# Gram-matrix attention over channels, then a routed expert feed-forward block

A Trainium2 kernel in raw Bass, and a series of changes to it. Each change is traced through the code, then its result is given.

The kernel normalizes each batch in groups of 512 tokens, builds a Gram matrix of the channels on TensorE, turns it into mixing weights, and adds the normalized mixture to the residual. It then normalizes again, runs a shared feed-forward chunk per group, and routes tokens to experts through a scratch tensor in HBM. One Python table, `schedule`, lists steps by place; every engine walks the places in the same order and runs the steps that it has a handler for. Semaphores order the engines, most of them counted per group, and those in the opening list start at `OPEN` = 4. Many matmul operands are split into a high part and a low part, with the low part made by subtracting the high one.

## The inputs

The reference program's inputs, by name, type and shape:

~~~text
L0_attn_x: float32 [4, 2048, 256]
L0_attn_Wqk: float32 [256, 256]
L0_attn_Wv: float32 [256, 256]
L0_attn_Wo: float32 [256, 256]
L0_attn_tau: float32 [16, 1, 1]
L0_ffn_ln_g: float32 [256]
L0_ffn_ln_b: float32 [256]
L0_ffn_Wr: float32 [256, 7]
L0_ffn_W1: float32 [7, 256, 1024]
L0_ffn_W3: float32 [7, 256, 1024]
L0_ffn_W2: float32 [7, 1024, 256]
L0_ffn_W1s: float32 [256, 1024]
L0_ffn_W3s: float32 [256, 1024]
L0_ffn_W2s: float32 [1024, 256]
~~~

## The kernel

This version passes the check below. Parts that the changes do not touch are left out, as marked.

~~~python
from contextlib import ExitStack
import numpy as np
import concourse.bass as bass
from concourse import mybir
ALU = mybir.AluOpType
ACT = mybir.ActivationFunctionType
AX = mybir.AxisListType
F32 = mybir.dt.float32
F32R = mybir.dt.float32r
BF16 = mybir.dt.bfloat16
I32 = mybir.dt.int32
U32 = mybir.dt.uint32
P = 128
EPS = 1e-5
BIG = 3.0e38
OPEN = 4
TOP_K = 2
NOMINAL_TOKENS = 4 * 512
class Chain:
    def __init__(self, eng, sem, base):
        self.eng, self.sem, self.base, self.n = eng, sem, base, 0
    def step(self, ins):
        self.n += 1
        ins.then_inc(self.sem, 1)
    def settle(self):
        self.eng.wait_ge(self.sem, self.base + self.n)
    def link(self, ins):
        self.step(ins)
        self.settle()
def sandwich_kernel(nc, x_in, Wqk, Wv, Wo, tau, ln_g, ln_b, Wr, W1, W3, W2, W1s, W3s, W2s, x_turned, out):
    B, N, D = x_in.shape
    T = B * N
    H = tau.shape[0]
    DH = D // H
    KC = D // P
    HB = P // DH
    F = W1s.shape[1]
    FM = F // P
    E = Wr.shape[1]
    CAP = -(-int(NOMINAL_TOKENS * TOP_K * 5) // (4 * E))
    GT = 4
    GW = GT * P
    NT = T // P
    NG = T // GW
    GB = N // GW
    TB = N // P
    ST = -(-CAP // P)
    LASTW = CAP - (ST - 1) * P
    HELD = 2
    FIRST = NG - HELD
    HALF = ST // 2
    UW = D + 2
    TOK, GAP = D, D + 1
    SENT = 2 * GT * 16
    ROOM = ST * P
    SPARE = 3
    CLEAR = 4
    SENT_ROWS = 32 * SPARE * P
# ... lines 59 to 62 left out
    x2_d = nc.dram_tensor("x2_scratch", (T, D), F32, kind="Internal").ap()
    sent_d = nc.dram_tensor("sent_scratch", (SENT_ROWS + 2 * GT * 2 * P, UW), F32, kind="Internal").ap()
    sent_t = sent_d[0:SENT_ROWS, :].rearrange("(r p k) w -> p r (k w)", p=P, k=SPARE)
    y_d = nc.dram_tensor("y_scratch", (T + SPARE * P, D), F32, kind="Internal").ap()
    x2_t = x2_d.rearrange("(g t p) d -> g p t d", p=P, t=GT)
    y_t = y_d[0:T, :].rearrange("(g t p) d -> g p t d", p=P, t=GT)
    hT_d = nc.dram_tensor("hT_scratch", (NG, P, KC * GW), F32, kind="Internal").ap()
# ... lines 70 to 73 left out
    NZERO = HELD * GT + SPARE
    y_zero = y_d[FIRST * GW:T + SPARE * P, :].rearrange("(t p) d -> t p d", p=P)
    with ExitStack() as ctx:
        def sb(name, shape, dt=F32):
            return ctx.enter_context(nc.sbuf_tensor("sb_" + name, shape, dt))
        def sem(name):
            return ctx.enter_context(nc.semaphore(name))
        bank = [ctx.enter_context(nc.psum_tensor(f"bank{i}", [P, 512], F32)) for i in range(8)]
# ... lines 82 to 138 left out
        TX, TY = 6, 6
# ... lines 140 to 204 left out
        wvT_ok = sem("wvT_ok")
        x_in_s = [sem(f"x_in{i}") for i in range(2)]
        a_chain = sem("a_chain")
        a_var = sem("a_var")
        a_rstd = sem("a_rstd")
        xn_ok = sem("xn_ok")
        xhi_ok = sem("xhi_ok")
        xlo_ok = sem("xlo_ok")
        xT_in = [sem(f"xT_in{i}") for i in range(GB)]
        xthi_ok = sem("xthi_ok")
        xtlo_ok = sem("xtlo_ok")
        g_done = sem("g_done")
        m_chain = sem("m_chain")
# ... lines 218 to 292 left out
        NCONST = 21
        H_LOADS = 16 * (GB - 1)
        MA, MP, MD = 6, 6, 5
        PIECES = 6
# ... lines 297 to 303 left out
        def shared_chunk(b, j, wide=False):
            c = Chunk(b * GB + j, (j + HELD) % 2, 0, [P] * GT, b * H_LOADS + 16 * j, PIECES, wide=wide)
            c.stored = b * (8 * GB) + 16 * (j // 2)
            return c
# ... lines 308 to 313 left out
        def held_chunk(h):
            return Chunk(FIRST + 2 * E + h, h % 2, 0, [P] * GT, (B - 1) * H_LOADS + 16 * (GB - HELD + h),
                         (E + 2) * PIECES, wide=True)
        def first_chunks():
            cs = [shared_chunk(n // GB, n % GB, n >= FIRST - 2) for n in range(FIRST)]
            return list(zip([None] + cs[:-1], cs, cs[1:] + [expert_chunk(0, 0, 1)]))
        def routed_chunks(eng, body):
# ... lines 321 to 326 left out
            body(expert_chunk(E - 1, 0, 1), expert_chunk(E - 1, 1, 1), held_chunk(0))
        def held_chunks(body, between=lambda place: None):
            seq = [expert_chunk(E - 1, 1, 1)] + [held_chunk(h) for h in range(HELD)] + [None]
            for h in range(HELD):
                body(seq[h], seq[h + 1], seq[h + 2], lambda place: between(2 * FM * h + place))
        def stored(s):
            return sum((n + HELD) % 2 == s for n in range(FIRST))
        NCH = NG + 2 * E
        def piece(j, wset, stage):
            if j < 4:
                return wup_hi[wset][:, j // 2, j % 2, :], wup_lo[wset][:, j // 2, j % 2, :], stage[j % 3]
            m0 = (j - 4) * (FM // 2)
            return (wdn_hi[wset][:, m0:m0 + FM // 2, :], wdn_lo[wset][:, m0:m0 + FM // 2, :],
                    stage[j % 3].rearrange("p (m d) -> p m d", d=D))
        LAST0 = 10
        BESIDE = min((2 * FM * HELD - LAST0) // 2, NG - 1)
        LAST_AT = [LAST0 + 2 * (g * (2 * FM * HELD - LAST0) // (2 * BESIDE)) for g in range(BESIDE)]
        PLACES = 2 * FM * GB
        BEFORE = 56
        END = 2 * FM * FIRST
        schedule = [[] for _ in range(BEFORE + END)]
        def put(b, origin, q, names):
            for name, at in names:
                schedule[BEFORE + origin + at].append((name, b, q))
        X_STEPS = (("x_stats", 0), ("x_norm", 3), ("x_high", 4), ("x_part", 5), ("x_gram", 7))
        T_STEPS = (("x_turned", (13, 16, 18, 20)), ("x_keep", (16, 18, 21, 23)), ("x_low", (17, 19, 22, 24)))
        M_STEPS = ("m_gram", "m_turn", "m_sym", "m_times_wqk", "m_keep_t", "m_dots", "m_keep_s", "m_diag", "m_rowdiag",
                   "m_logits", "m_exp", "m_softmax", "m_times_wo", "m_keep_n", "m_times_wv", "m_high", "m_low")
        X_FIRST_AT = (("x_stats", (8, 9, 11, 13)), ("x_norm", (10, 12, 14, 15)), ("x_gram", (10, 12, 14, 15)),
                      ("x_turned", (14, 14, 14, 15)), ("x_keep", (16, 18, 24, 26)), ("x_low", (19, 20, 34, 34)))
        M_FIRST_AT = (20, 22, 23, 24, 25, 26, 27, 28, 30, 31, 32, 33, 34, 35, 36, 36, 37)
        M_AT_PLACES = (0, 1, 1, 2, 2, 3, 3, 4, 5, 5, 6, 7, 8, 8, 9, 9, 10)
        O_STEPS = (("o_mix", 0), ("o_stats", 1), ("o_norm", 3), ("o_apply", 3), ("o_add", 5), ("u_stats", 7),
                   ("u_norm", 9), ("u_turn0", 11), ("u_turn1", 12), ("u_route", 14), ("u_copy", 15))
        O_NAMES = [name for name, _ in O_STEPS]
        R_NAMES = ("r_top", "r_next", "u_count", "u_slot", "u_place")
        def put_routing(b, origin, pairs, firsts):
            for pair in range(2):
                put(b, origin, pair, zip(R_NAMES, pairs[pair]))
            for q in range(GB):
                put(b, origin, q, [(f"u_send{t}", firsts[q] + t) for t in range(GT)])
        for name, places in X_FIRST_AT:
            for q, at in enumerate(places):
                put(0, -BEFORE, q, [(name, at)])
        put(0, -BEFORE, 0, zip(M_STEPS, M_FIRST_AT))
        put(0, -BEFORE, 0, [("scale_taus", 25)])
        for j, at in enumerate((17, 19, 19, 29, 33, 34)):
            put(0, -BEFORE, j, [("w_first", at)])
        for j, at in enumerate((19, 24, 24, 34, 38, 38)):
            put(0, -BEFORE, j, [("w_first_low", at)])
        for j, at in ((3, 21), (4, 22), (5, 23)):
            put(0, -BEFORE, j, [("w_load", at)])
        for k, at in enumerate((21, 23, 24, 31, 42, 46, 50, 54)):
            put(0, -BEFORE, k, [("clear", at)])
        put(0, -BEFORE, 0, [("silu_ready", 38)])
        for q, places in enumerate(((-14, -13, -12, -12, -11, -10, -8, -7, -6, 1, 2),
                                    (-13, -4, -3, -3, -1, 0, 2, 4, 5, 7, 8),
                                    (-9, 0, 2, 2, 4, 6, 8, 9, 10, 12, 13),
                                    (5, 7, 9, 9, 11, 12, 14, 15, 16, 18, 19))):
            put(0, 0, q, zip(O_NAMES, places))
        put(0, 0, 0, [("h_first", -5)])
        put_routing(0, 0, ((8, 8, 11, 11, 12), (21, 23, 26, 27, 28)), (13, 17, 33, 37))
        X_AT, MIX_AT = (None, 14, 72, 131), (None, 46, 105, 164)
        for b in range(1, B):
            put(b, X_AT[b] - 8 if b > 1 else 0, 0, [("x_first", 0)])
            for q in range(GB):
                put(b, X_AT[b] + 4 * q, q, X_STEPS)
                put(b, X_AT[b], q, [(name, places[q]) for name, places in T_STEPS])
# ... lines 395 to 403 left out
        put(B - 1, 0, 0, [("indices", 200)])
        def o_bank(b, q):
            return 2 if isinstance(b, int) and b == 0 and q == 1 else 4
        WEIGHTS_AT = (1, 3, 5, 7, 9, 11)
        LOW_BEHIND = 2
        def opens(b, q):
            return b == 0 and q == 0
        def attend(steps, place):
            for name, b, q in schedule[BEFORE + place]:
                if name in steps:
                    steps[name](b, q)
        CLEARS = 32 // CLEAR
        block = ctx.enter_context(nc.Block())
        @block.sync
        def _(sp):
            for k in range(2):
                sp.dma_start(x2[:, k, :, :], x_t[k]).then_inc(xres_in[k], 16)
            for opened in (hT_ok, g_done, o_ok, m_act, lno_ok, x2_ok, *x2_out, u_ok, ut_ps, lg_ps,
                           lg_ok, r_slot, r_read, xhi_ok, xlo_ok, xn_ok, b_ps, ht_ps, h_out, act_ok, silu_ok, alo_ok, dn_done,
                           y_sb, *y_out):
                sp.sem_inc(opened, OPEN)
            def load_piece(w, j, up, dn, stage):
                if not (isinstance(w, int) and w == 0 and j < 3):
                    sp.wait_ge(w_lo, w * PIECES + (j - 2))
                    sp.sem_inc(sp_go, 1)
                if j < 4:
                    src = up[j // 2][(j % 2) * P:(j % 2 + 1) * P, :]
                    dst = stage[j % 3]
                else:
                    half = FM // 2
                    src = dn.rearrange("(m p) d -> p m d", p=P)[:, (j - 4) * half:(j - 3) * half, :]
                    dst = stage[j % 3].rearrange("p (m d) -> p m d", d=D)
                sp.dma_start(dst, src).then_inc(stage_in[j % 3], 16)
            def load_x(b, q):
                sp.dma_start(xin[:, q % 2, :, :], x_t[b * GB + q]).then_inc(x_in_s[q % 2], 16)
            def load_turned(b, q):
                if b == 0 and q < 2:
                    return
                if b > 0 and q > 1:
                    sp.wait_ge(xtlo_ok, b * GB + (q - 1))
                    sp.sem_inc(sp_go, 1)
                sp.wait_ge(xn_ok, OPEN + b * GB + (q % 2 + 3))
                sp.sem_inc(sp_go, 1)
                sp.dma_start(turned_at(b, q), xT_t[b][:, :, q * GW:(q + 1) * GW]).then_inc(xT_in[q], 16)
            def first_x(b, q):
# ... lines 449 to 452 left out
            def next_x(b, q):
                if b > 0 and q < 2:
                    sp.wait_ge(xn_ok, OPEN + b * GB + (q + 1))
                    sp.sem_inc(sp_go, 1)
                    load_x(b, q + 2)
            def load_res(b, q):
# ... lines 459 to 461 left out
                sp.sem_inc(sp_go, 1)
                sp.dma_start(x2[:, q % 2, :, :], x_t[b * GB + q]).then_inc(xres_in[q % 2], 16)
            def first_res(b, q):
                if b > 0:
                    for k in range(2):
                        load_res(b, k)
            def store_x2(b, q):
                sp.wait_ge(x2_ok, OPEN + b * GB + (q + 1))
                sp.sem_inc(sp_go, 1)
                sp.dma_start(x2_t[b * GB + q], x2[:, q % 2, :, :]).then_inc(x2_out[q % 2], 16)
            def next_res(b, q):
                if q < 2:
                    load_res(b, q + 2)
# ... lines 475 to 492 left out
            def w_load(b, j):
                load_piece(0, j, [W1s, W3s], W2s, stage_first)
            steps = {"x_turned": load_turned, "x_first": first_x, "x_norm": next_x, "m_dots": first_res, "u_stats": store_x2, "u_turn0": next_res,
                     "u_turn1": store_h, "clear": clear, "w_load": w_load, "w_next": w_next}
            def load_h(b, j):
                n = b * GB + j
                sp.wait_ge(h_out, OPEN + b * H_LOADS + 16 * j)
                sp.sem_inc(sp_go, 1)
                sp.wait_ge(hlo_ok, n)
                sp.sem_inc(sp_go, 1)
                if j == 1:
                    sp.wait_ge(lg_ps, OPEN + b * GB + 1)
                    sp.sem_inc(sp_go, 1)
                sp.dma_start(flat_h(hfull), hT_d[n]).then_inc(h_in, 16)
            def store_y(b, j):
                sp.wait_ge(y_sb, OPEN + b * GB + (j + 1))
                sp.sem_inc(sp_go, 1)
                k = (j + HELD) % 2
                sp.dma_start(y_t[b * GB + j], ysb[:, k, :, :]).then_inc(y_out[k], 16)
            def weight(dst, src, done):
                sp.dma_start(dst if dst is tsb else dst[:, :, :],
                             src.rearrange("(k p) n -> p k n", p=P)).then_inc(done, 16)
            for k in range(2):
                sp.sem_inc(x_in_s[k], 16)
# ... lines 517 to 527 left out
            with nc.allow_non_contiguous_dma(reason="vectors of 256 values"):
                for dst, src in ((gcol, ln_g), (bcol, ln_b)):
                    sp.dma_start(dst[:, :], src.rearrange("(k p) -> p k", p=P)).then_inc(vec_in, 16)
                for h in range(HB):
                    src = tau.rearrange("(k h) a b -> (a b) h k", h=HB)[:, h, :]
                    sp.dma_start(taus[h * DH:(h + 1) * DH, :], src.broadcast_to([DH, KC])).then_inc(tau_in, 16)
            sp.wait_ge(const_ok, NCONST)
            for place in range(-BEFORE, 0):
                attend(steps, place)
            def shared_places(n):
                b, j = n // GB, n % GB
                for place in range(2 * FM):
                    if place == (6 if n == 0 else 2) and j < GB - 1 and n + 1 < FIRST:
                        load_h(b, j + 1)
                    if place == 6 and n > 0:
                        store_y(*divmod(n - 1, GB))
                    attend(steps, 2 * FM * n + place)
            for n in range(FIRST):
                shared_places(n)
# ... lines 547 to 552 left out
            def load_held(h):
                sp.wait_ge(hlo_ok, held_chunk(h).n)
                sp.dma_start(flat_h(hfull), hT_d[FIRST + h]).then_inc(h_in, 16)
            load_held(0)
            for j in range(PIECES):
# ... lines 558 to 565 left out
            for k in range(TX):
                sp.dma_start(last_x[k], last_view(x2_d, k)).then_inc(t_x[k], 16)
            sp.wait_ge(w_lo, PIECES * (E + 2))
            for k in range(2):
                sp.wait_ge(added[k], 16 * HALF * E)
# ... lines 571 to 586 left out
        def _(pool):
            v = nc.gpsimd
            n_const = [0]
            def made(ins, settle=False):
                n_const[0] += 1
                ins.then_inc(const_ok, 1)
                if settle:
                    pool.wait_ge(const_ok, n_const[0])
# ... lines 595 to 619 left out
                                 pattern=[[P, KC], [-1, D]], channel_multiplier=1))
            made(v.affine_select(out=headmask[:, :, :], in_=headmask[:, :, :], compare_op=ALU.is_ge, fill=0.0,
                                 base=0, pattern=[[-DH, HB], [0, DH]], channel_multiplier=1), True)
            made(v.affine_select(out=headmask[:, :, :], in_=headmask[:, :, :], compare_op=ALU.is_ge, fill=0.0,
                                 base=DH - 1, pattern=[[DH, HB], [0, DH]], channel_multiplier=-1))
            assert n_const[0] == NCONST
            def x_rstd(b, q):
                pool.wait_ge(a_var, b * GB + (q + 1))
                v.tensor_tensor(rstdX[:, q % 2, :], veX[:, q, :], mhalf[:, :], ALU.pow).then_inc(a_rstd, 1)
            def o_rstd(b, q):
                pool.wait_ge(b_var, b * GB + (q + 1))
                v.tensor_tensor(rstdB[:, :], veB[:, :], mhalf[:, :], ALU.pow).then_inc(b_rstd, 1)
            def u_rstd(b, q):
                pool.wait_ge(b_var2, b * GB + (q + 1))
                v.tensor_tensor(rstd2[:, :], ve2[:, :], mhalf[:, :], ALU.pow).then_inc(b_rstd2, 1)
            def u_send(t):
                def step(b, q):
                    if t == 0:
                        pool.wait_ge(r_slot, OPEN + b * 2 + (q // 2 + 1))
                        if isinstance(b, int) and b == 0 and q == 0:
                            for k in range(2):
                                pool.wait_ge(none_in[k], 16 * CLEARS // 2)
                        if q > 1:
                            pool.wait_ge(sent[q - 2], b * SENT + SENT)
                        else:
                            pool.wait_ge(sent[q + 2], b * SENT)
                        pool.sem_inc(pool_go, 1)
                    for c in range(2):
                        pool.indirect_dma_start(sent_d, bass.IndirectOffsetOnAxis(ap=sendto[:, q, t, c:c + 1], axis=0),
                                                u[q][:, t, :], None).then_inc(sent[q], 16)
                return step
            steps = {"x_stats": x_rstd, "o_stats": o_rstd, "u_stats": u_rstd,
                     "u_send0": u_send(0), "u_send1": u_send(1), "u_send2": u_send(2), "u_send3": u_send(3)}
            for place in range(-BEFORE, END):
                attend(steps, place)
            def gather(e, part):
                if not (isinstance(e, int) and e == 0):
                    pool.wait_ge(gathered[part], e * (16 * HALF))
                pool.sem_inc(pool_go, 1)
# ... lines 659 to 680 left out
            def release(e, part):
                if not (isinstance(e, int) and e == 0):
                    pool.wait_ge(added[part], e * (16 * HALF))
                pool.sem_inc(ysb_free[part], 1)
# ... lines 685 to 730 left out
                pool.wait_ge(t_var, g + 1)
                v.tensor_tensor(t_scale[g % 3], veA[:, :], mhalf[:, :], ALU.pow).then_inc(t_rstd, 1)
        @block.scalar
        def _(act_e):
            s = nc.scalar
            def x_high(b, q):
                act_e.wait_ge(xn_ok, OPEN + b * GB + (q + 1))
                act_e.wait_ge(g_done, OPEN + b * GB + q - 1)
                s.activation(xx[q % 2][:, :, 0, :], xnorm[q % 2][:, :, :], ACT.Copy).then_inc(xhi_ok, 1)
            def x_keep(b, q):
                cols = slice(q * GW, (q + 1) * GW)
                act_e.wait_ge(xT_in[q], 16 * (b + 1))
                act_e.wait_ge(o_ok, OPEN + (b - 1) * GB + (q + 1))
                s.activation(xT_hi[:, :, cols], turned_at(b, q), ACT.Copy).then_inc(xthi_ok, 1)
            def m_step(dst, src, ready, count, func=ACT.Copy):
                def step(b, q):
                    act_e.wait_ge(ready, b * (MP if ready is m_pe else MD) + count)
                    s.activation(dst, src, func).then_inc(m_act, 1)
                return step
            def m_gram(b, q):
                act_e.wait_ge(g_done, OPEN + b * GB + GB)
                act_e.wait_ge(x2_ok, OPEN + b * GB)
                if b == 0:
                    s.activation(gf[:, 0, :], bank[4][:, 0:D], ACT.Copy).then_inc(m_act, 1)
# ... lines 755 to 757 left out
            def keep_s(b, q):
                act_e.wait_ge(lg_ps, OPEN + b * GB)
                act_e.wait_ge(h_out, OPEN + b * H_LOADS)
                m_step(hr[:, 0, 0:KC * P], bank[6][:, 0:KC * P], m_pe, 3)(b, q)
            def o_apply(b, q):
                act_e.wait_ge(b_nb, b * GB + (q + 1))
                act_e.wait_ge(x2_ok, OPEN + b * GB + q)
                for t in range(GT):
                    ins = s.activation(ln_o[:, t, :], bank[o_bank(b, q) + t // 2][:, (t % 2) * D:(t % 2 + 1) * D],
# ... lines 767 to 771 left out
                def step(b, q):
                    if opens(b, q) and k == 1:
                        return
                    act_e.wait_ge(ut_ps, OPEN + b * (2 * GB) + (2 * q + k + 1))
                    act_e.wait_ge(lg_ps, OPEN + b * GB + q)
                    if b == 0 and q == 0:
                        act_e.wait_ge(vec_in, 48)
                    if q == 0:
                        act_e.wait_ge(hlo_ok, b * GB)
                    else:
                        act_e.wait_ge(h_out, OPEN + b * H_LOADS + 16 * (q - 1))
                    if opens(b, q):
                        s.activation(h_hi[:, shared_chunk(0, 0).slot, 0, :], bank[6][:, :], ACT.Identity,
                                     scale=gcol[:, 0:1], bias=bcol[:, 0:1]).then_inc(first_hi, 1)
                    s.activation((hfull if q == 0 else hr)[:, k, :], bank[6 + k][:, :], ACT.Identity,
                                 scale=gcol[:, k:k + 1], bias=bcol[:, k:k + 1]).then_inc(hT_ok, 1)
# ... lines 788 to 821 left out
            def high(c, m):
                act_e.wait_ge(act_ok, OPEN + c.n * FM + (m + 1))
                act_e.wait_ge(dn_done, OPEN + c.n * FM + (m - 3))
                s.activation(act_hi[:, m % 4, 0:c.w], act[:, m % 2, 0:c.w], ACT.Copy).then_inc(ahi_ok, 1)
# ... lines 826 to 864 left out
            def h_first(b, q):
                slot = shared_chunk(0, 0).slot
                act_e.wait_ge(hT_ok, OPEN + 2)
                s.activation(h_hi[:, slot, 1, :], hfull[:, 1, :], ACT.Copy).then_inc(hhi_ok, 1)
            def silu_ready(b, q):
                act_e.wait_ge(const_ok, NCONST)
                s.activation(nothing[:, :], ones[:, 0:1], ACT.Silu)
# ... lines 872 to 878 left out
            def body_and_weights(prev, c, nxt):
                def weights(place):
                    if place in WEIGHTS_AT and c.slot == 1:
                        high_piece(c.expert + 2, WEIGHTS_AT.index(place), 1 - c.wset, stage_later)
                body(prev, c, nxt, weights)
            routed_chunks(act_e, body_and_weights)
            def last_norm(g, half):
                if half == 0:
                    act_e.wait_ge(t_nb, g + 1)
# ... lines 888 to 893 left out
            def last_pass(place):
                at = place - place % 2 - 2
                if at in LAST_AT:
                    last_norm(LAST_AT.index(at), place % 2)
# ... lines 898 to 904 left out
        def _(pe):
            t_ = nc.tensor
            def three(o, a_hi, a_lo, b_hi, b_lo, start, stop):
                t_.matmul(o, a_lo, b_hi, start=start, stop=False, skip_group_check=True)
                t_.matmul(o, a_hi, b_lo, start=False, stop=False, skip_group_check=True)
                return t_.matmul(o, a_hi, b_hi, start=False, stop=stop, skip_group_check=True)
            def x_gram(b, q):
                if b == 0:
                    pe.wait_ge(xn_ok, OPEN + (q + 1))
                else:
                    pe.wait_ge(xlo_ok, OPEN + (b - 1) * GB + (q + 1))
                if q == 0:
                    pe.wait_ge(lno_ok, OPEN + b * GB)
                for t in range(GT):
                    for k in range(KC):
                        if b == 0:
                            a, o, c = xnorm[q % 2][:, t, :], k * P, D
                        else:
                            a, o, c = xx[q % 2][:, t, :, :].rearrange("p h d -> p (h d)"), k * P, 2 * D
                        ins = t_.matmul(bank[4 + k][:, o:c], a[:, k * P:(k + 1) * P], a[:, o:c],
                                        start=(q == 0 and t == 0), stop=(q == GB - 1 and t == GT - 1))
                ins.then_inc(g_done, 1)
            def m_turn(b, q):
# ... lines 928 to 936 left out
                o = 0 if b == 0 else D
                t_.transpose(bank[6][:, o:o + P], gf[:, 0, P:D], ident[:, :]).then_inc(m_pe, 1)
            def m_times_wqk(b, q):
                if b == 0:
                    pe.wait_ge(const_in, 32)
                    pe.wait_ge(m_chain, 1)
                else:
                    pe.wait_ge(m_dve, b * MD + 1)
                for c in (1, 0):
                    if b == 0 and c == 0:
# ... lines 947 to 958 left out
            def m_rowdiag(b, q):
                pe.wait_ge(m_dve, b * MD + 2)
                t_.matmul(bank[5][:, 0:KC * P], ones[:, :], hr[:, 0, KC * P:2 * KC * P],
                          start=True, stop=True).then_inc(m_pe, 1)
# ... lines 963 to 1003 left out
                def step(b, q):
                    if opens(b, q):
                        first_turn(k)
                        return
                    if k == 0:
                        pe.wait_ge(u_ok, OPEN + b * GB + (q + 1))
                        pe.wait_ge(hT_ok, OPEN + b * (2 * GB) + 2 * q)
                        if q == GB - 1:
                            pe.wait_ge(r_read, OPEN + b * 2 + 1)
                    else:
                        pe.wait_ge(lg_ok, OPEN + b * GB + q)
                    for t in range(GT):
                        ins = t_.transpose(bank[6 + k][:, t * P:(t + 1) * P], u[q][:, t, k * P:(k + 1) * P], ident[:, :])
                    ins.then_inc(ut_ps, 1)
# ... lines 1018 to 1051 left out
                    pe.wait_ge(hf_ok, c.x * 2 + k)
                for t, w in enumerate(c.widths):
                    ins = t_.transpose(bank[7][:, t * P:t * P + w], rows[0:w, c.slot, t, k * P:(k + 1) * P],
                                       ident[0:w, 0:w])
                ins.then_inc(ht_ps, 1)
            def up(c, m, first_wide):
                opening = isinstance(c.n, int) and c.n == 0 and m == 0
                if opening:
                    pe.wait_ge(first_lo, 1)
                    pe.wait_ge(w_lo, 4)
                elif m == 0:
                    pe.wait_ge(hlo_ok, c.n + 1)
                    pe.wait_ge(w_lo, c.opening)
                back = 1 if c.wide and not (first_wide and m == 0) else 0
                for which, freed, full in ((0, silu_ok, a_ps), (1, act_ok, b_ps)):
                    o = bank[(4 if c.wide and m % 2 else 0) + which][:, 0:c.w]
                    pe.wait_ge(freed, OPEN + c.n * FM + (m - back))
                    for k in range(KC):
                        if opening and k == 1:
                            pe.wait_ge(hlo_ok, 1)
                        wh = wup_hi[c.wset][:, which, k, m * P:(m + 1) * P]
                        wl = wup_lo[c.wset][:, which, k, m * P:(m + 1) * P]
                        ins = three(o, wh, wl, h_hi[:, c.slot, k, 0:c.w], h_lo[:, c.slot, k, 0:c.w],
                                    k == 0, k == KC - 1)
                    ins.then_inc(full, 1)
            def down(c, m):
                pe.wait_ge(alo_ok, OPEN + c.n * FM + (m + 1))
                if m == 0:
                    pe.wait_ge(y_sb, OPEN + c.n)
                    if isinstance(c.n, int) and c.n == 0:
                        pe.wait_ge(lno_ok, OPEN + 2)
                        pe.wait_ge(w_lo, c.opening)
                for t, w in enumerate(c.widths):
                    cols = slice(t * P, t * P + w)
                    ins = three(bank[2 + t // 2][0:w, (t % 2) * D:(t % 2 + 1) * D],
                                act_hi[:, m % 4, cols], act_lo[:, m % 4, cols],
                                wdn_hi[c.wset][:, m, :], wdn_lo[c.wset][:, m, :],
                                m == 0 and t % 2 == 0, m == FM - 1)
                ins.then_inc(dn_done, 1)
            def body(prev, c, nxt, between=lambda place: None):
                first_wide = c.wide and prev is not None and not prev.wide
                for m in range(FM):
# ... lines 1094 to 1096 left out
                        turn(nxt, m - 4)
                    if m >= 2:
                        down(c, m - 2)
                    elif prev is not None:
                        down(prev, m + FM - 2)
                    between(2 * m + 1)
            pe.wait_ge(const_ok, NCONST)
            pe.wait_ge(wv_in, 16)
            for k in range(KC):
                for c in range(KC):
                    ins = t_.matmul(bank[6][:, k * D:(k + 1) * D], tsb[:, c, k * P:(k + 1) * P], center[:, c, :],
                                    start=(c == 0), stop=(c == KC - 1))
            ins.then_inc(wvT_ps, 1)
            def keep_clock(step, n):
                def paced(b, q):
                    step(b, q)
                    for _ in range(n.get((b, q), 0)):
                        t_.matmul(bank[0][:, 0:P], onesb[:, :], onesb[:, :], start=True, stop=True)
# ... lines 1115 to 1129 left out
        def _(dve):
            v = nc.vector
            SQ = float(np.sqrt(np.float32(N)))
            def stats(ch, src, st_, mv_, between=lambda t: None):
                for t in range(GT):
                    between(t)
                    ins = v.bn_stats(st_[:, t, :], src(t))
                ch.link(ins)
                dve.sem_inc(dve_go, 1)
                for t in range(GT):
                    ins = v.bn_aggr(mv_[:, t, :], st_[:, t, :])
                ch.link(ins)
            def x_from(b, q):
                return x2[:, q, :, :] if b == 0 and q < 2 else xin[:, q % 2, :, :]
            def x_stats(b, q):
                if b == 0 and q < 2:
                    dve.wait_ge(xres_in[q], 16)
                else:
                    dve.wait_ge(x_in_s[q % 2], b * (8 * GB) + 16 * (q // 2 + 1))
                ch = Chain(dve, a_chain, (b * GB + q) * 2)
                x = x_from(b, q)
                stats(ch, lambda t: x[:, t, :], stX[:, q % 2, :, :], mvX[:, q % 2, :, :])
                v.tensor_scalar(veX[:, q, :], mvX[:, q % 2, :, 1], EPS, None, ALU.add).then_inc(a_var, 1)
            def x_norm(b, q):
                g = b * GB + q
                dve.wait_ge(a_rstd, g + 1)
                if g < GB + 2:
                    dve.wait_ge(g_done, OPEN + g - 1)
                else:
                    dve.wait_ge(xhi_ok, OPEN + g - GB - 1)
                    dve.wait_ge(xlo_ok, OPEN + g - GB - 1)
                for t in range(GT):
                    ins = v.tensor_scalar(xnorm[q % 2][:, t, :], x_from(b, q)[:, t, :], mvX[:, q % 2, t, 0:1],
                                          rstdX[:, q % 2, t:t + 1],
                                          ALU.subtract, ALU.mult)
                ins.then_inc(xn_ok, 1)
            def x_low(b, q):
                cols = slice(q * GW, (q + 1) * GW)
                dve.wait_ge(xthi_ok, b * GB + (q + 1))
                v.tensor_tensor(xT_lo[:, :, cols], turned_at(b, q), xT_hi[:, :, cols].bitcast(F32),
                                ALU.subtract).then_inc(xtlo_ok, 1)
            M_AT = {"turn": 0, "logits": 1, "softmax": 6}
            M_STEPS = 9
# ... lines 1173 to 1185 left out
            def m_sym(b, q):
                dve.wait_ge(m_chain, b * M_STEPS + 1)
                dve.wait_ge(m_pe, b * MP + 1)
                if b == 0:
                    v.tensor_copy(gf[:, 1, 0:P], bank[6][:, 0:P]).then_inc(m_dve, 1)
                    return
                v.tensor_tensor(gflat, gflat, bank[6][:, :], ALU.add).then_inc(m_dve, 1)
            def m_diag(b, q):
                dve.wait_ge(m_act, OPEN + b * MA + 3)
# ... lines 1195 to 1198 left out
            def m_logits(b, q):
# ... lines 1200 to 1211 left out
                for k in range(KC):
                    ins = v.tensor_scalar(lc[:, k, :], lc[:, k, :], small[:, 1, k:k + 1], None, ALU.subtract)
                ins.then_inc(m_dve, 1)
            def m_softmax(b, q):
                ch = Chain(dve, m_chain, b * M_STEPS + M_AT["softmax"])
# ... lines 1217 to 1222 left out
                for k in range(KC):
                    own = lc[:, k, :].rearrange("p (a e) -> p a e", a=1).broadcast_to([P, HB, DH])
                    ins = v.tensor_tensor(sD[:, k, :].rearrange("p (h e) -> p h e", e=DH), headmask[:, :, :],
                                          own, ALU.mult)
                ins.then_inc(m_dve, 1)
            def m_low(b, q):
                flat = lambda t: t.rearrange("p k d -> p (k d)")
                dve.wait_ge(m_act, OPEN + b * MA + 6)
                v.tensor_tensor(flat(m_lo[:, :, :]), bank[4][:, :], flat(m_hi[:, :, :]).bitcast(F32),
                                ALU.subtract).then_inc(m_dve, 1)
            def o_stats(b, q):
                ch = Chain(dve, b_chain, (b * GB + q) * 2)
                def half(t):
                    if opens(b, q) and t == 0:
                        dve.wait_ge(o_half, 1)
                    if t == (GT // 2 if opens(b, q) else 0):
                        dve.wait_ge(o_ok, OPEN + b * GB + (q + 1))
                stats(ch, lambda t: bank[o_bank(b, q) + t // 2][:, (t % 2) * D:(t % 2 + 1) * D], stB, mvB, half)
                v.scalar_tensor_tensor(out=veB[:, :], in0=veX[:, q, :], scalar=EPS, in1=mvB[:, :, 1],
                                       op0=ALU.mult, op1=ALU.add).then_inc(b_var, 1)
            def o_norm(b, q):
                dve.wait_ge(b_rstd, b * GB + (q + 1))
                v.scalar_tensor_tensor(out=nbiasB[:, :], in0=mvB[:, :, 0], scalar=-1.0, in1=rstdB[:, :],
                                       op0=ALU.mult, op1=ALU.mult).then_inc(b_nb, 1)
            def x_part(b, q):
                dve.wait_ge(xhi_ok, OPEN + (b - 1) * GB + (q + 1))
                v.tensor_tensor(xx[q % 2][:, :, 1, :], xnorm[q % 2][:, :, :], xx[q % 2][:, :, 0, :].bitcast(F32),
                                ALU.subtract).then_inc(xlo_ok, 1)
            def add_half(h):
                dve.wait_ge((lno_half, lno_ok)[h], (1, OPEN + 1)[h])
                cut = slice(2 * h, 2 * h + 2)
                v.tensor_tensor(x2[:, 0, cut, :], ln_o[:, cut, :], x2[:, 0, cut, :], ALU.add).then_inc((x2_half, x2_ok)[h], 1)
                dve.wait_ge((x2_half, x2_ok)[h], (1, OPEN + 1)[h])
            def o_add(b, q):
                if opens(b, q):
                    dve.wait_ge(xres_in[0], 16)
                    return
                dve.wait_ge(lno_ok, OPEN + b * GB + (q + 1))
                dve.wait_ge(xres_in[q % 2], b * (16 * (GB // 2)) + 16 * (q // 2 + 1))
                v.tensor_tensor(x2[:, q % 2, :, :], ln_o[:, :, :], x2[:, q % 2, :, :], ALU.add).then_inc(x2_ok, 1)
            def u_stats(b, q):
                ch = Chain(dve, u_chain, (b * GB + q) * 2)
                if not opens(b, q):
                    dve.wait_ge(x2_ok, OPEN + b * GB + (q + 1))
                stats(ch, lambda t: x2[:, q % 2, t, :], st2, mv2,
                      lambda t: add_half(t // 2) if opens(b, q) and t % 2 == 0 else None)
                v.tensor_scalar(ve2[:, :], mv2[:, :, 1], 1.0 + EPS, EPS * EPS, ALU.mult, ALU.add).then_inc(b_var2, 1)
            def u_norm(b, q):
                g = b * GB + q
                dve.wait_ge(b_rstd2, g + 1)
                if not (isinstance(b, int) and b == 0):
                    dve.wait_ge(sent[q], b * SENT)
                    dve.wait_ge(ut_ps, OPEN + g * 2 - 2 * (GB - 1))
                elif q in (1, 2):
                    dve.wait_ge(w_lo, PIECES)
                elif q == 0:
                    dve.wait_ge(m_pe, MP)
                else:
                    for k in range(2):
                        dve.wait_ge(none_in[k], 16 * CLEARS // 2)
                for t in range(GT):
                    ins = v.tensor_scalar(u[q][:, t, 0:D], x2[:, q % 2, t, :], mv2[:, t, 0:1], rstd2[:, t:t + 1],
                                          ALU.subtract, ALU.mult)
                    if opens(b, q) and t % 2:
                        ins.then_inc((u_half, u_ok)[t // 2], 1)
                ins = v.tensor_copy(u[q][:, :, TOK], tokid[:, bass.ds(g * GT, GT)])
                if not opens(b, q):
                    ins.then_inc(u_ok, 1)
# ... lines 1291 to 1296 left out
            R_STEPS, S_STEPS = 9, 8
            def u_copy(b, q):
                g = b * GB + q
                dve.wait_ge(lg_ps, OPEN + g + 1)
                v.tensor_copy(lg[:, q % 2 * GT:(q % 2 + 1) * GT, :], logits).then_inc(lg_ok, 1)
# ... lines 1302 to 1344 left out
                ch.link(v.tensor_tensor(place_of[:, :, :, :], place_of[:, :, :, :], oh[:, :, :, :], ALU.mult))
                ch.link(v.tensor_reduce(pos[:, :, :], place_of[:, :, :, :], AX.X, ALU.add))
                ch.step(v.tensor_copy(sendto[:, 2 * pair:2 * pair + 2, :, :].rearrange("p q t c -> p (q t) c"),
                                      pos[:, :, :]))
                ch.settle()
                dve.sem_inc(r_slot, 1)
            steps = {"x_stats": x_stats, "x_norm": x_norm, "x_part": x_part, "x_low": x_low, "o_add": o_add,
                     "m_turn": m_sum, "m_sym": m_sym, "m_diag": m_diag, "m_logits": m_logits,
                     "m_softmax": m_softmax, "m_low": m_low, "o_stats": o_stats, "o_norm": o_norm,
                     "u_stats": u_stats, "u_norm": u_norm, "u_turn1": first_keep, "u_copy": u_copy, "r_top": r_top, "r_next": r_next,
                     "u_slot": u_slot, "u_place": u_place}
            def low_piece(w, j, wset, stage):
                hi, lo, src = piece(j, wset, stage)
                dve.wait_ge(w_hi, w * PIECES + (j + 1))
                v.tensor_tensor(lo, src, hi.bitcast(F32), ALU.subtract).then_inc(w_lo, 1)
            def prep(c):
                if c.expert is not None:
# ... lines 1362 to 1369 left out
                v.tensor_tensor(h_lo[:, c.slot, :, 0:c.w], hfull[:, :, 0:c.w],
                                h_hi[:, c.slot, :, 0:c.w].bitcast(F32), ALU.subtract).then_inc(hlo_ok, 1)
            def low(c, m):
                dve.wait_ge(ahi_ok, c.n * FM + (m + 1))
                dve.wait_ge(dn_done, OPEN + c.n * FM + (m - 3))
                v.tensor_tensor(act_lo[:, m % 4, 0:c.w], act[:, m % 2, 0:c.w],
                                act_hi[:, m % 4, 0:c.w].bitcast(F32), ALU.subtract).then_inc(alo_ok, 1)
            def gates(c):
                par, cols = 1 - c.wset, bass.ds(c.expert * ST + c.slot * HALF, HALF)
# ... lines 1379 to 1438 left out
                def weights(place):
                    if place - LOW_BEHIND in WEIGHTS_AT and c.slot == 1:
                        low_piece(c.expert + 2, WEIGHTS_AT.index(place - LOW_BEHIND), 1 - c.wset, stage_later)
# ... lines 1442 to 1454 left out
            def last_bias(g):
                dve.wait_ge(t_rstd, g + 1)
                v.scalar_tensor_tensor(out=t_bias[g % 3], in0=mv[:, :, 0], scalar=-1.0, in1=t_scale[g % 3],
                                       op0=ALU.mult, op1=ALU.mult).then_inc(t_nb, 1)
# ... lines 1459 to 1470 left out
            def last_pass(place):
                at = place - place % 2
                if at in LAST_AT:
                    last_step(LAST_AT.index(at), place % 2)
# ... lines 1475 to 1481 left out
_INS = ['L0_attn_x', 'L0_attn_Wqk', 'L0_attn_Wv', 'L0_attn_Wo', 'L0_attn_tau', 'L0_ffn_ln_g', 'L0_ffn_ln_b',
        'L0_ffn_Wr', 'L0_ffn_W1', 'L0_ffn_W3', 'L0_ffn_W2', 'L0_ffn_W1s', 'L0_ffn_W3s', 'L0_ffn_W2s']
def kernel(**inputs):
# ... lines 1485 to 1490 left out
    for name in _INS:
        a = _np.ascontiguousarray(inputs[name])
        arrays[f"in_{name}_dram"] = a
        args.append(nc.dram_tensor(f"in_{name}_dram", a.shape, _mybir.dt.from_np(a.dtype), kind="ExternalInput").ap())
    turned = _np.ascontiguousarray(_np.asarray(inputs["L0_attn_x"]).transpose(0, 2, 1))
    arrays["in_x_turned_dram"] = turned
    args.append(nc.dram_tensor("in_x_turned_dram", turned.shape, _mybir.dt.from_np(turned.dtype), kind="ExternalInput").ap())
    shape = arrays["in_L0_attn_x_dram"].shape
    args.append(nc.dram_tensor("out_0_dram", shape, _mybir.dt.float32, kind="ExternalOutput").ap())
# ... lines 1500 to 1503 left out
~~~

## The check

Each version is built for the chip and then run in the instruction-level simulator with its race detector on. The run must end, and the outputs must be finite and agree with the reference within bounds. A version can fail by a data race (a PSUM bank conflict among them), a semaphore race, a deadlock, NaN or inf, wrong values, a read of memory that it has not written, or a refusal by the build. The simulator fills memory that was never written with NaN and refuses most reads of bytes that still belong to an earlier tile.

## Change 1, to the kernel above

This one passes the check and is taken as given; later changes start from it.

~~~diff
--- before.py
+++ after.py
@@ -208,6 +208,7 @@
         a_var = sem("a_var")
         a_rstd = sem("a_rstd")
         xn_ok = sem("xn_ok")
+        xn_tile = sem("xn_tile")
         xhi_ok = sem("xhi_ok")
         xlo_ok = sem("xlo_ok")
         xT_in = [sem(f"xT_in{i}") for i in range(GB)]
@@ -352,7 +353,7 @@
         T_STEPS = (("x_turned", (13, 16, 18, 20)), ("x_keep", (16, 18, 21, 23)), ("x_low", (17, 19, 22, 24)))
         M_STEPS = ("m_gram", "m_turn", "m_sym", "m_times_wqk", "m_keep_t", "m_dots", "m_keep_s", "m_diag", "m_rowdiag",
                    "m_logits", "m_exp", "m_softmax", "m_times_wo", "m_keep_n", "m_times_wv", "m_high", "m_low")
-        X_FIRST_AT = (("x_stats", (8, 9, 11, 13)), ("x_norm", (10, 12, 14, 15)), ("x_gram", (10, 12, 14, 15)),
+        X_FIRST_AT = (("x_stats", (8, 9, 11, 13)), ("x_norm", (9, 12, 14, 15)), ("x_gram", (10, 12, 14, 15)),
                       ("x_turned", (14, 14, 14, 15)), ("x_keep", (16, 18, 24, 26)), ("x_low", (19, 20, 34, 34)))
         M_FIRST_AT = (20, 22, 23, 24, 25, 26, 27, 28, 30, 31, 32, 33, 34, 35, 36, 36, 37)
         M_AT_PLACES = (0, 1, 1, 2, 2, 3, 3, 4, 5, 5, 6, 7, 8, 8, 9, 9, 10)
@@ -368,9 +369,10 @@
         for name, places in X_FIRST_AT:
             for q, at in enumerate(places):
                 put(0, -BEFORE, q, [(name, at)])
+        put(0, -BEFORE, 1, [("x_sums", 10)])
         put(0, -BEFORE, 0, zip(M_STEPS, M_FIRST_AT))
         put(0, -BEFORE, 0, [("scale_taus", 25)])
-        for j, at in enumerate((17, 19, 19, 29, 33, 34)):
+        for j, at in enumerate((17, 19, 19, 29, 33, 36)):
             put(0, -BEFORE, j, [("w_first", at)])
         for j, at in enumerate((19, 24, 24, 34, 38, 38)):
             put(0, -BEFORE, j, [("w_first_low", at)])
@@ -380,12 +382,12 @@
             put(0, -BEFORE, k, [("clear", at)])
         put(0, -BEFORE, 0, [("silu_ready", 38)])
         for q, places in enumerate(((-14, -13, -12, -12, -11, -10, -8, -7, -6, 1, 2),
-                                    (-13, -4, -3, -3, -1, 0, 2, 4, 5, 7, 8),
-                                    (-9, 0, 2, 2, 4, 6, 8, 9, 10, 12, 13),
-                                    (5, 7, 9, 9, 11, 12, 14, 15, 16, 18, 19))):
+                                    (-13, -4, 0, 0, 1, 2, 4, 5, 6, 8, 9),
+                                    (-9, 4, 6, 6, 7, 8, 10, 11, 12, 14, 15),
+                                    (7, 9, 11, 11, 13, 14, 16, 17, 18, 20, 21))):
             put(0, 0, q, zip(O_NAMES, places))
         put(0, 0, 0, [("h_first", -5)])
-        put_routing(0, 0, ((8, 8, 11, 11, 12), (21, 23, 26, 27, 28)), (13, 17, 33, 37))
+        put_routing(0, 0, ((10, 12, 13, 13, 14), (23, 25, 28, 29, 30)), (15, 19, 35, 39))
         X_AT, MIX_AT = (None, 14, 72, 131), (None, 46, 105, 164)
         for b in range(1, B):
             put(b, X_AT[b] - 8 if b > 1 else 0, 0, [("x_first", 0)])
@@ -537,7 +539,7 @@
             def shared_places(n):
                 b, j = n // GB, n % GB
                 for place in range(2 * FM):
-                    if place == (6 if n == 0 else 2) and j < GB - 1 and n + 1 < FIRST:
+                    if place == (8 if n == 0 else 2) and j < GB - 1 and n + 1 < FIRST:
                         load_h(b, j + 1)
                     if place == 6 and n > 0:
                         store_y(*divmod(n - 1, GB))
@@ -909,13 +911,13 @@
                 t_.matmul(o, a_hi, b_lo, start=False, stop=False, skip_group_check=True)
                 return t_.matmul(o, a_hi, b_hi, start=False, stop=stop, skip_group_check=True)
             def x_gram(b, q):
-                if b == 0:
-                    pe.wait_ge(xn_ok, OPEN + (q + 1))
-                else:
+                if b > 0:
                     pe.wait_ge(xlo_ok, OPEN + (b - 1) * GB + (q + 1))
                 if q == 0:
                     pe.wait_ge(lno_ok, OPEN + b * GB)
                 for t in range(GT):
+                    if b == 0:
+                        pe.wait_ge(*((xn_tile, q * (GT - 1) + (t + 1)) if t < GT - 1 else (xn_ok, OPEN + (q + 1))))
                     for k in range(KC):
                         if b == 0:
                             a, o, c = xnorm[q % 2][:, t, :], k * P, D
@@ -1100,6 +1102,9 @@
                     elif prev is not None:
                         down(prev, m + FM - 2)
                     between(2 * m + 1)
+            pe.wait_ge(const_ok, 3)
+            for _ in range(70):
+                t_.matmul(bank[0][:, 0:P], onesb[:, :], onesb[:, :], start=True, stop=True)
             pe.wait_ge(const_ok, NCONST)
             pe.wait_ge(wv_in, 16)
             for k in range(KC):
@@ -1148,8 +1153,20 @@
                     dve.wait_ge(x_in_s[q % 2], b * (8 * GB) + 16 * (q // 2 + 1))
                 ch = Chain(dve, a_chain, (b * GB + q) * 2)
                 x = x_from(b, q)
+                if b == 0 and q == 1:
+                    for t in range(GT):
+                        ins = v.bn_stats(stX[:, 1, t, :], x[:, t, :])
+                    ch.step(ins)
+                    return
                 stats(ch, lambda t: x[:, t, :], stX[:, q % 2, :, :], mvX[:, q % 2, :, :])
                 v.tensor_scalar(veX[:, q, :], mvX[:, q % 2, :, 1], EPS, None, ALU.add).then_inc(a_var, 1)
+            def x_sums(b, q):
+                ch = Chain(dve, a_chain, (b * GB + q) * 2 + 1)
+                ch.settle()
+                for t in range(GT):
+                    ins = v.bn_aggr(mvX[:, 1, t, :], stX[:, 1, t, :])
+                ch.link(ins)
+                v.tensor_scalar(veX[:, q, :], mvX[:, 1, :, 1], EPS, None, ALU.add).then_inc(a_var, 1)
             def x_norm(b, q):
                 g = b * GB + q
                 dve.wait_ge(a_rstd, g + 1)
@@ -1162,6 +1179,8 @@
                     ins = v.tensor_scalar(xnorm[q % 2][:, t, :], x_from(b, q)[:, t, :], mvX[:, q % 2, t, 0:1],
                                           rstdX[:, q % 2, t:t + 1],
                                           ALU.subtract, ALU.mult)
+                    if b == 0 and t < GT - 1:
+                        ins.then_inc(xn_tile, 1)
                 ins.then_inc(xn_ok, 1)
             def x_low(b, q):
                 cols = slice(q * GW, (q + 1) * GW)
@@ -1348,7 +1367,7 @@
                                       pos[:, :, :]))
                 ch.settle()
                 dve.sem_inc(r_slot, 1)
-            steps = {"x_stats": x_stats, "x_norm": x_norm, "x_part": x_part, "x_low": x_low, "o_add": o_add,
+            steps = {"x_stats": x_stats, "x_sums": x_sums, "x_norm": x_norm, "x_part": x_part, "x_low": x_low, "o_add": o_add,
                      "m_turn": m_sum, "m_sym": m_sym, "m_diag": m_diag, "m_logits": m_logits,
                      "m_softmax": m_softmax, "m_low": m_low, "o_stats": o_stats, "o_norm": o_norm,
                      "u_stats": u_stats, "u_norm": u_norm, "u_turn1": first_keep, "u_copy": u_copy, "r_top": r_top, "r_next": r_next,
~~~

## Change 2, on top of change 1

~~~diff
--- before.py
+++ after.py
@@ -736,7 +736,7 @@
         def _(act_e):
             s = nc.scalar
             def x_high(b, q):
-                act_e.wait_ge(xn_ok, OPEN + b * GB + (q + 1))
+                act_e.wait_ge(xn_ok, OPEN + (b - 1) * GB + (q + 1))
                 act_e.wait_ge(g_done, OPEN + b * GB + q - 1)
                 s.activation(xx[q % 2][:, :, 0, :], xnorm[q % 2][:, :, :], ACT.Copy).then_inc(xhi_ok, 1)
             def x_keep(b, q):
~~~

The change lowers by GB the xn_ok count for which x_high waits before copying xnorm into the high half of xx. Two things are to be checked: whether xnorm[q % 2] holds the normalized rows of batch b and group q when x_high reads it, and whether x_part subtracts a high half made from the same rows of xnorm that it reads.

In the printed schedule `x_high` appears only for b of at least 1. At b = 1, q = 0 its new wait is `xn_ok` at OPEN + 1, a count that `x_norm` of group 0 in batch 0 already supplied. Its other wait is `g_done` at OPEN + 3. `x_norm` of batch 1, group 0 has g = 4 and waits for `g_done` at OPEN + 3 as well. One increment thus releases both the vector engine's four writes of `xnorm[0]` and the scalar engine's read of all of `xnorm[0]`. No count orders the read behind those writes, so `x_high` can read batch 0's group 2 rows or a mixture: a data race on `xnorm[0]`.

`x_part` waits only for `xhi_ok`, which `x_high` raises. It subtracts that high half from `xnorm[0]`, which the vector queue has been rewriting for batch 1, so the halves can belong to different rows. `xhi_ok` also no longer implies that `x_norm` has completed.

Verdict: it fails with a data race.

Result: the version failed with a data race.

~~~text
RaceCondition: Single-core race (core 0)
READ(sb_xn) without proper synchronization with prior op WRITE(sb_xn) which is DVE instruction #238, but this READ is only synchronized with DVE instructions through #237.
Prior Instruction I-10445 : DVE TensorScalarPtr wait:S[g_done]>=7 out=[dt.float32@sb_xn_set:[[1024, 128], [1, 256]]] in=[dt.float32@sb_xin_set:[[2048, 128], [1, 256]], dt.float32@sb_mvX_set:[[16, 128], [1, 1]], dt.float32@sb_rstdX_set:[[8, 128], [1, 1]]] op0=AluOpType.subtract reverse0=False op1=AluOpType.mult reverse1=False apply_transpose=False is_tensor_scalar_addr=False is_scalar_tensor_tensor=False is_tensor_tensor_scan=False negate_second_output=False 
[cut]
~~~

## Change 3, on top of change 1

~~~diff
--- before.py
+++ after.py
@@ -1057,20 +1057,14 @@
                                        ident[0:w, 0:w])
                 ins.then_inc(ht_ps, 1)
             def up(c, m, first_wide):
-                opening = isinstance(c.n, int) and c.n == 0 and m == 0
-                if opening:
-                    pe.wait_ge(first_lo, 1)
-                    pe.wait_ge(w_lo, 4)
-                elif m == 0:
+                if m == 0:
                     pe.wait_ge(hlo_ok, c.n + 1)
-                    pe.wait_ge(w_lo, c.opening)
+                    pe.wait_ge(w_lo, 4 if isinstance(c.n, int) and c.n == 0 else c.opening)
                 back = 1 if c.wide and not (first_wide and m == 0) else 0
                 for which, freed, full in ((0, silu_ok, a_ps), (1, act_ok, b_ps)):
                     o = bank[(4 if c.wide and m % 2 else 0) + which][:, 0:c.w]
                     pe.wait_ge(freed, OPEN + c.n * FM + (m - back))
                     for k in range(KC):
-                        if opening and k == 1:
-                            pe.wait_ge(hlo_ok, 1)
                         wh = wup_hi[c.wset][:, which, k, m * P:(m + 1) * P]
                         wl = wup_lo[c.wset][:, which, k, m * P:(m + 1) * P]
                         ins = three(o, wh, wl, h_hi[:, c.slot, k, 0:c.w], h_lo[:, c.slot, k, 0:c.w],
@@ -1102,9 +1096,6 @@
                     elif prev is not None:
                         down(prev, m + FM - 2)
                     between(2 * m + 1)
-            pe.wait_ge(const_ok, 3)
-            for _ in range(70):
-                t_.matmul(bank[0][:, 0:P], onesb[:, :], onesb[:, :], start=True, stop=True)
             pe.wait_ge(const_ok, NCONST)
             pe.wait_ge(wv_in, 16)
             for k in range(KC):
~~~

The change replaces the split opening waits in up by one hlo_ok wait and one w_lo wait before the first matmul, and removes the seventy warm-up matmuls. Two things are to be checked: whether hlo_ok at 1 implies that both k slices of h_hi and h_lo for the first chunk are written, and whether no later step relies on the removed const_ok wait or bank[0] writes.

The first chunk's increment of `hlo_ok` sits on the vector engine's k = 1 subtraction into `h_lo`, made in `h_first` behind the k = 0 one, and the two read both slices of `h_hi`. On the scalar queue, slice 0 of the first chunk's `h_hi` is written at `u_turn0`, place -7, and slice 1 by `h_first` at -5, after `hT_ok` at OPEN + 2. `load_h` also waits for `hlo_ok` at 1 before it refills `hfull`, so by that count the subtractions have read both slices. With c.n = 0, `c.n + 1` is that 1, and it covers everything k = 0 and k = 1 read. The `w_lo` count stays 4, the four up pieces.

Moving the wait ahead of k = 0 delays matmuls that increment nothing: `full` is raised only after the k loop. No producer of `hlo_ok` can depend on them.

The removed wait for `const_ok` at 3 is followed by `pe.wait_ge(const_ok, NCONST)` at 21, which is stronger. The seventy matmuls wrote `bank[0][:, 0:P]` with no increment, and `up` starts that bank afresh with `start` at k == 0.

Verdict: it passes the check.

Result: the version passed the check.

## Change 4, on top of change 1

~~~diff
--- before.py
+++ after.py
@@ -911,13 +911,13 @@
                 t_.matmul(o, a_hi, b_lo, start=False, stop=False, skip_group_check=True)
                 return t_.matmul(o, a_hi, b_hi, start=False, stop=stop, skip_group_check=True)
             def x_gram(b, q):
-                if b > 0:
+                if b == 0:
+                    pe.wait_ge(xn_ok, OPEN + (q + 1))
+                else:
                     pe.wait_ge(xlo_ok, OPEN + (b - 1) * GB + (q + 1))
                 if q == 0:
                     pe.wait_ge(lno_ok, OPEN + b * GB)
                 for t in range(GT):
-                    if b == 0:
-                        pe.wait_ge(*((xn_tile, q * (GT - 1) + (t + 1)) if t < GT - 1 else (xn_ok, OPEN + (q + 1))))
                     for k in range(KC):
                         if b == 0:
                             a, o, c = xnorm[q % 2][:, t, :], k * P, D
~~~

The change makes x_gram in the first batch wait once on xn_ok for the whole group, in place of waiting for each tile, the first three through xn_tile. Two things are to be checked: whether xn_ok at OPEN + (q + 1) implies that all GT tiles of xnorm[q % 2] are written, and whether the g_done waits in x_norm can still be met with x_gram starting later.

`x_norm` issues its four `tensor_scalar` instructions in ascending t on the vector queue, and `ins.then_inc(xn_ok, 1)` is attached to the last, tile 3. The queue is strict FIFO, so one increment of `xn_ok` follows all four writes of `xnorm[q % 2]`. Sync adds OPEN once, and each group adds one, so OPEN + (q + 1) is group q's own increment. The single wait covers every tile that the loop reads.

`g_done` rises once per `x_gram`, on its last matmul. `x_norm` waits for OPEN + g - 1: for group 2 that is OPEN + 1, raised by `x_gram` of group 0, which needs `xn_ok` at OPEN + 1 from `x_norm` of group 0. Group 3 needs `x_gram` 1, and so `x_norm` 1. Groups 0 and 1 wait for OPEN - 1 and OPEN, which sync supplies. Every wait reaches two groups back on a queue that has already passed that step, so a later start of `x_gram` closes no circle.

`xn_tile` still receives three increments per group, 12 in all, and nothing printed waits for it any longer.

Verdict: it passes the check.

Result: the version passed the check.

## Change 5, on top of change 1

~~~diff
--- before.py
+++ after.py
@@ -382,7 +382,7 @@
             put(0, -BEFORE, k, [("clear", at)])
         put(0, -BEFORE, 0, [("silu_ready", 38)])
         for q, places in enumerate(((-14, -13, -12, -12, -11, -10, -8, -7, -6, 1, 2),
-                                    (-13, -4, 0, 0, 1, 2, 4, 5, 6, 8, 9),
+                                    (-13, -4, 0, 0, 1, 3, 5, 6, 7, 9, 10),
                                     (-9, 4, 6, 6, 7, 8, 10, 11, 12, 14, 15),
                                     (7, 9, 11, 11, 13, 14, 16, 17, 18, 20, 21))):
             put(0, 0, q, zip(O_NAMES, places))
~~~

The change moves the first batch's second-group steps from u_stats through u_copy one place later. Two things are to be checked: whether u_copy for that group still precedes r_top of the first pair in the vector engine's order, and whether the store made at u_turn1 still precedes, on the sync queue, the load_h whose h_out wait counts it.

Group 1's `u_copy` now lies at place 10, where the first pair's `r_top` also lies. The loop that puts `O_NAMES` runs before `put_routing`, so the list at place 10 holds `u_copy` first, and `attend` runs a list in order. The vector engine therefore fills group 1's part of `lg` before `r_top` is issued. PE's `u_turn1` of group 2 at 12 waits for `lg_ok` at OPEN + 2, supplied by that copy, and `u_route` at 9 still precedes group 2's `u_turn0` at 11.

`load_h(0, 1)` waits for `h_out` at OPEN + 16, the first store counted by `H_LOADS`, which is group 1's because group 0 stays in `hfull`. Sync issues that store in `attend` at place 7, and `load_h` stands ahead of `attend` at place 8. The store is queued one place before the wait.

The statistics still follow their inputs: `u_stats` at 3 comes after `o_add` at 1, and `u_norm` at 5 has used `mv2` and `rstd2` before group 2's `u_stats` at 8 rewrites them.

Verdict: it passes the check.

Result: the version passed the check.
